# Start-up of the gather pipeline: three plain fills, table joining moved to GpSimd and direct loads, first-fill schedule and linear-term gathers

A Trainium2 kernel in raw Bass, reviewed for correctness before it was run.

## The reference

~~~python
import numpy as np
import jax
import jax.numpy as jnp
def _softmax(x, axis=-1):
    return jax.nn.softmax(x, axis=axis)
def _gelu(x):
    return jax.nn.gelu(x, approximate=True)
def _silu(x):
    return jax.nn.silu(x)
def _sigmoid(x):
    return jax.nn.sigmoid(x)
def _layernorm(x, axis=-1, eps=1e-05):
    m = jnp.mean(x, axis=axis, keepdims=True)
    v = jnp.var(x, axis=axis, keepdims=True)
    return (x - m) / jnp.sqrt(v + eps)
def _scatter_add(tgt, idx, src, axis=0):
    return tgt.at[idx].add(src)
def _segment_sum(src, seg, n):
    return jax.ops.segment_sum(src, seg, n)
kernel_name = 'mk_rec_standalone_d1_rec_r8_4e0ca1'
def setup_inputs(seed: int=0):
    np.random.seed(seed)
    _w = jnp.asarray
    def _rec_inputs():
        import jax
        import jax.numpy as jnp
        _rk = jax.random.key(seed)
        r_x = jnp.stack([jax.random.randint(jax.random.fold_in(jax.random.fold_in(_rk, 1), 0), (2048,), 72, 99964, jnp.int32), jax.random.randint(jax.random.fold_in(jax.random.fold_in(_rk, 1), 1), (2048,), 78, 99917, jnp.int32), jax.random.randint(jax.random.fold_in(jax.random.fold_in(_rk, 1), 2), (2048,), 131, 99898, jnp.int32), jax.random.randint(jax.random.fold_in(jax.random.fold_in(_rk, 1), 3), (2048,), 78, 99862, jnp.int32), jax.random.randint(jax.random.fold_in(jax.random.fold_in(_rk, 1), 4), (2048,), 17, 99945, jnp.int32), jax.random.randint(jax.random.fold_in(jax.random.fold_in(_rk, 1), 5), (2048,), 152, 99949, jnp.int32), jax.random.randint(jax.random.fold_in(jax.random.fold_in(_rk, 1), 6), (2048,), 81, 99775, jnp.int32), jax.random.randint(jax.random.fold_in(jax.random.fold_in(_rk, 1), 7), (2048,), 79, 99885, jnp.int32), jax.random.randint(jax.random.fold_in(jax.random.fold_in(_rk, 1), 8), (2048,), 71, 99987, jnp.int32), jax.random.randint(jax.random.fold_in(jax.random.fold_in(_rk, 1), 9), (2048,), 29, 99954, jnp.int32), jax.random.randint(jax.random.fold_in(jax.random.fold_in(_rk, 1), 10), (2048,), 28, 99945, jnp.int32), jax.random.randint(jax.random.fold_in(jax.random.fold_in(_rk, 1), 11), (2048,), 55, 99939, jnp.int32), jax.random.randint(jax.random.fold_in(jax.random.fold_in(_rk, 1), 12), (2048,), 18, 99907, jnp.int32), jax.random.randint(jax.random.fold_in(jax.random.fold_in(_rk, 1), 13), (2048,), 3, 99946, jnp.int32), jax.random.randint(jax.random.fold_in(jax.random.fold_in(_rk, 1), 14), (2048,), 6, 99946, jnp.int32), jax.random.randint(jax.random.fold_in(jax.random.fold_in(_rk, 1), 15), (2048,), 190, 99935, jnp.int32), jax.random.randint(jax.random.fold_in(jax.random.fold_in(_rk, 1), 16), (2048,), 96, 99865, jnp.int32), jax.random.randint(jax.random.fold_in(jax.random.fold_in(_rk, 1), 17), (2048,), 20, 99964, jnp.int32), jax.random.randint(jax.random.fold_in(jax.random.fold_in(_rk, 1), 18), (2048,), 45, 99917, jnp.int32), jax.random.randint(jax.random.fold_in(jax.random.fold_in(_rk, 1), 19), (2048,), 32, 99942, jnp.int32), jax.random.randint(jax.random.fold_in(jax.random.fold_in(_rk, 1), 20), (2048,), 1, 99938, jnp.int32), jax.random.randint(jax.random.fold_in(jax.random.fold_in(_rk, 1), 21), (2048,), 5, 99978, jnp.int32), jax.random.randint(jax.random.fold_in(jax.random.fold_in(_rk, 1), 22), (2048,), 1, 12483, jnp.int32), jax.random.randint(jax.random.fold_in(jax.random.fold_in(_rk, 1), 23), (2048,), 131, 99973, jnp.int32), jax.random.randint(jax.random.fold_in(jax.random.fold_in(_rk, 1), 24), (2048,), 46, 99986, jnp.int32), jax.random.randint(jax.random.fold_in(jax.random.fold_in(_rk, 1), 25), (2048,), 11, 12488, jnp.int32), jax.random.randint(jax.random.fold_in(jax.random.fold_in(_rk, 1), 26), (2048,), 22, 99973, jnp.int32), jax.random.randint(jax.random.fold_in(jax.random.fold_in(_rk, 1), 27), (2048,), 33, 99714, jnp.int32), jax.random.randint(jax.random.fold_in(jax.random.fold_in(_rk, 1), 28), (2048,), 39, 99987, jnp.int32), jax.random.randint(jax.random.fold_in(jax.random.fold_in(_rk, 1), 29), (2048,), 97, 99990, jnp.int32), jax.random.randint(jax.random.fold_in(jax.random.fold_in(_rk, 1), 30), (2048,), 15, 99971, jnp.int32), jax.random.randint(jax.random.fold_in(jax.random.fold_in(_rk, 1), 31), (2048,), 14, 99990, jnp.int32)], axis=0)
        return r_x
    r_x = _rec_inputs()
    def _L0_rec_setup():
        import jax, jax.numpy as jnp
        import numpy as np
        F = 32
        B = 256
        K = 64
        H = 64
        VOCAB = 12500
        key = jax.random.key(seed)
        ks = jax.random.split(key, 7)
        x = jax.random.randint(ks[0], (F, B), 0, VOCAB)
        emb_v = jax.random.normal(ks[1], (VOCAB, K), jnp.float32) * 0.05
        at_w = jax.random.normal(ks[2], (K, H), jnp.float32) * 0.1
        at_b = jnp.zeros((H,), jnp.float32)
        at_h = jax.random.normal(ks[3], (H, 1), jnp.float32) * 0.1
        p = jax.random.normal(ks[4], (K, 1), jnp.float32) * 0.1
        w0 = jnp.zeros((), jnp.float32)
        w1 = jax.random.normal(ks[5], (VOCAB, 1), jnp.float32) * 0.05
        return {'x': x, 'emb_v': emb_v, 'at_w': at_w, 'at_b': at_b, 'at_h': at_h, 'p': p, 'w0': w0, 'w1': w1}
    _L0_rec_all = _L0_rec_setup()
    _L0_rec_in = {k: v for k, v in _L0_rec_all.items() if k in ('emb_v', 'at_w', 'at_b', 'at_h', 'p', 'w0', 'w1')}
    del _L0_rec_all
    return {'r_x': r_x, 'L0_rec_emb_v': _L0_rec_in['emb_v'], 'L0_rec_at_w': _L0_rec_in['at_w'], 'L0_rec_at_b': _L0_rec_in['at_b'], 'L0_rec_at_h': _L0_rec_in['at_h'], 'L0_rec_p': _L0_rec_in['p'], 'L0_rec_w0': _L0_rec_in['w0'], 'L0_rec_w1': _L0_rec_in['w1']}
def reference(r_x, L0_rec_emb_v, L0_rec_at_w, L0_rec_at_b, L0_rec_at_h, L0_rec_p, L0_rec_w0, L0_rec_w1):
    import jax
    import jax.numpy as jnp
    def _L0_rec_ref(x, emb_v, at_w, at_b, at_h, p, w0, w1):
        import jax, jax.numpy as jnp
        import numpy as np
        F = 32
        B = 256
        K = 64
        H = 64
        VOCAB = 12500
        V = emb_v[x]
        iu, ju = np.triu_indices(F, k=1)
        VV = V[iu] * V[ju]
        hid = jax.nn.relu(jnp.einsum('pbk,kh->pbh', VV, at_w) + at_b)
        score = jnp.einsum('pbh,ho->pbo', hid, at_h)
        pooled = jnp.sum(VV * score, axis=0)
        at_fm_score = pooled @ p
        fm1 = w0 + jnp.sum(w1[x], axis=0)
        logit = at_fm_score + fm1
        prob = jax.nn.sigmoid(logit)
        return prob
    y = _L0_rec_ref(r_x, L0_rec_emb_v, L0_rec_at_w, L0_rec_at_b, L0_rec_at_h, L0_rec_p, L0_rec_w0, L0_rec_w1)
    return y
_drawn_inputs = setup_inputs
def setup_inputs(seed=0):
    import zlib
    import numpy as np
    out = dict(_drawn_inputs(seed))
    spreads = {'L0_rec_at_b': (0.0, 0.8)}
    factors = {'L0_rec_emb_v': 5.784,
     'L0_rec_at_w': 8.0,
     'L0_rec_at_h': 8.0,
     'L0_rec_p': 7.795,
     'L0_rec_w1': 7.883}
    for name, (base, spread) in spreads.items():
        noise = np.random.default_rng([zlib.crc32(name.encode()), seed]).standard_normal(out[name].shape)
        drawn = base * np.exp(spread * noise) if base else spread * noise
        out[name] = jnp.asarray(drawn.astype(out[name].dtype))
    for name, factor in factors.items():
        out[name] = (out[name] * factor).astype(out[name].dtype)
    return out
~~~

## The kernel before

This version passed the check below.

~~~python
from contextlib import ExitStack
import concourse.bass as bass
from concourse import mybir
FIELDS, BATCH, EMB, HID, VOCAB = 32, 2048, 64, 64, 12500
QUARTERS = 4
NB = BATCH // QUARTERS
NM = NB // QUARTERS
FILL_M = 4
FILLS = NM // FILL_M
GROUP = FILL_M * QUARTERS
TILES = 2 * FILL_M
GATHERS = 2 * TILES
STEPS = FIELDS // 4
ROUNDS = 2 * STEPS
COLS = GROUP * FIELDS
ORDER = [(s, g) for s in range(STEPS) for g in range(2)]
FIRST_ORDER = [(s, g) for g in range(2) for s in range(STEPS // 2)] + ORDER[ROUNDS // 2:]
TURN_BEFORE = 8
SCORED_AFTER = {3: (-1, (6, 7)), 7: (0, (0, 1)), 11: (0, (2, 3)), 15: (0, (4, 5))}
LAST_STEPS = (6, 7)
X_SLOTS, H_SLOTS, Z_SLOTS = 4, 4, 3
ROW = EMB + 1
EMB_AT, W1_AT = (1, 0), (0, EMB)
JOINT = EMB + 2
RUN = 8
CHUNKS = VOCAB // (128 * RUN)
MAIN = 128 * RUN * CHUNKS
TAIL_RUN = 4
TAIL = (VOCAB - MAIN) // TAIL_RUN
HALF_CHUNKS = ((0, CHUNKS // 2), (CHUNKS // 2, CHUNKS))
def segments(s):
    n = FIELDS - 1 - 2 * s
    return [(s, FIELDS - n, n, 0), (STEPS * 2 - 1 - s, n, FIELDS - n, GROUP * n)]
def z_slot(r):
    return (r if r < TURN_BEFORE else r + 1) % Z_SLOTS
TURN_SLOT = TURN_BEFORE % Z_SLOTS
def z_before(r):
    if r == 2:
        return -3
    if r < 2:
        return r - 2
    return r - 2 if TURN_BEFORE <= r < TURN_BEFORE + 2 else r - 3
def afm_kernel(nc, r_x, emb_v, at_w, at_b, at_h, p, w0, w1, out):
    fp32, bf16 = mybir.dt.float32, mybir.dt.bfloat16
    int32, uint32 = mybir.dt.int32, mybir.dt.uint32
    ALU = mybir.AluOpType
    ACT = mybir.ActivationFunctionType
    AX = mybir.AxisListType
    table = nc.dram_tensor("table", (VOCAB, JOINT), fp32, kind="Internal").ap()
    ctx = ExitStack()
    with ctx:
        def sb(name, shape, dt=fp32):
            return ctx.enter_context(nc.sbuf_tensor(name, shape, dt))
        def ps(name, shape):
            return ctx.enter_context(nc.psum_tensor(name, shape, fp32))
        def sem(name):
            return ctx.enter_context(nc.semaphore(name))
        w_sb = sb("w_sb", [128, HID])
        bias = sb("bias", [128, 1])
        hcol = sb("hcol", [128, 1])
        pcol = sb("pcol", [128, 1])
        pmask = sb("pmask", [128, 2])
        w0_sb = sb("w0_sb", [QUARTERS, 1])
        ident = sb("ident", [128, 128])
        score_w = sb("score_w", [128, FIELDS // 2, FIELDS])
        zeros = sb("zeros", [128, COLS], bf16)
        upper = sb("upper", [128, FIELDS])
        jrow_i = sb("jrow_i", [128, FIELDS], int32)
        prow_i = sb("prow_i", [128, 1], int32)
        bits_i = sb("bits_i", [128, 4], int32)
        row_i = sb("row_i", [128, 1])
        row_q = sb("row_q", [128, 1])
        pick_Q = sb("pick_Q", [128, QUARTERS])
        pick = sb("pick", [128, QUARTERS, 2 * QUARTERS - 1])
        idx_raw = sb("idx_raw", [128, NB], int32)
        idx = sb("idx", [128, NB], uint32)
        joint_idx = sb("joint_idx", [128, NB], uint32)
        idx_stage = [sb(f"idx_stage{i}", [128, QUARTERS, FILL_M], uint32) for i in range(2)]
        raw = sb("raw", [128, CHUNKS, RUN, EMB])
        raw_w1 = sb("raw_w1", [128, CHUNKS, RUN])
        joined = sb("joined", [128, CHUNKS, RUN, JOINT])
        tail = sb("tail", [TAIL, TAIL_RUN, JOINT])
        tail_w1 = sb("tail_w1", [TAIL, TAIL_RUN])
        rows = [sb(f"rows{i}", [128, TILES, 2, ROW]) for i in range(2)]
        V = [sb(f"V{i}", [128, 2 * GROUP, FIELDS]) for i in range(2)]
        pV = sb("pV", [128, 2 * GROUP, 2, 2, FIELDS // 2])
        X = sb("X", [128, X_SLOTS, 2, 2 * COLS])
        H = sb("H", [128, H_SLOTS, 2, 2 * COLS])
        gram = [sb(f"gram{i}", [128, GROUP, FIELDS]) for i in range(2)]
        prod = sb("prod", [128, GROUP, FIELDS])
        idx_wrap, idx_sum = [z[:, :, :].rearrange("p b j -> p (b j)") for z in (gram[0], prod)]
        part = sb("part", [128, FILLS * GROUP])
        w1_all = sb("w1_all", [128, QUARTERS, NM])
        y_sb = sb("y_sb", [QUARTERS, QUARTERS, NM])
        warm = sb("warm", [QUARTERS, 1])
        Z = ps("Z", [128, Z_SLOTS, 2, COLS])
        SG = [ps(f"SG{i}", [128, GROUP, FIELDS]) for i in range(2)]
        logit = SG[0][0:QUARTERS, :, :].rearrange("a b j -> a (b j)")
        idx_loaded = sem("idx_loaded")
        idx_chain = sem("idx_chain")
        idx_ready = sem("idx_ready")
        idx_staged = sem("idx_staged")
        raw_loaded = [sem(f"raw_loaded{k}") for k in range(2)]
        tail_loaded = sem("tail_loaded")
        tail_joined = sem("tail_joined")
        rows_joined = [sem(f"rows_joined{k}") for k in range(2)]
        table_stored = sem("table_stored")
        small_loaded = sem("small_loaded")
        iotas_ready = sem("iotas_ready")
        mask_chain = sem("mask_chain")
        consts_ready = sem("consts_ready")
        pmask_ready = sem("pmask_ready")
        score_w_cleared = sem("score_w_cleared")
        ident_cleared = sem("ident_cleared")
        ident_ready = sem("ident_ready")
        w1_first = sem("w1_first")
        first_rows = [sem(f"first_rows{g}") for g in range(2)]
        first_turned = sem("first_turned")
        first_v = sem("first_v")
        second_rows = sem("second_rows")
        rows_gathered = [sem(f"rows_gathered{i}") for i in range(2)]
        rows_turned = sem("rows_turned")
        w1_kept = sem("w1_kept")
        v_ready = sem("v_ready")
        pv_ready = sem("pv_ready")
        x_ready = sem("x_ready")
        z_ready = sem("z_ready")
        hid_ready = sem("hid_ready")
        scored = sem("scored")
        gram_ready = sem("gram_ready")
        gram_masked = sem("gram_masked")
        prod_ready = sem("prod_ready")
        part_ready = sem("part_ready")
        sigmoid_loaded = sem("sigmoid_loaded")
        logit_ready = sem("logit_ready")
        y_ready = sem("y_ready")
        y_stored = sem("y_stored")
        block = ctx.enter_context(nc.Block())
        def over_fills(eng, fill):
            fill(0, 0, True, False)
            with eng.Fori(1, FILLS - 2, 2) as t:
                fill(t, 1, False, False)
                fill(t + 1, 0, False, False)
            fill(FILLS - 1, (FILLS - 1) % 2, False, True)
        def gathered(t, parity):
            return 16 * GATHERS // 2 * (t - parity)
        @block.sync
        def _(sp):
            for q in range(QUARTERS):
                sp.dma_start(idx_raw[q * FIELDS:(q + 1) * FIELDS, :],
                             r_x[:, q * NB:(q + 1) * NB]).then_inc(idx_loaded, 16)
            def chunks(dram, c0, c1):
                return dram[0:MAIN, :].rearrange("(c p r) k -> p c r k", p=128, r=RUN)[:, c0:c1, :, :]
            last_rows = [dram[MAIN:VOCAB, :].rearrange("(p r) k -> p r k", r=TAIL_RUN) for dram in (emb_v, table)]
            for k, (c0, c1) in enumerate(HALF_CHUNKS):
                sp.dma_start(raw[:, c0:c1, :, :], chunks(emb_v, c0, c1)).then_inc(raw_loaded[k], 16)
                sp.dma_start(raw_w1[:, c0:c1, :], w1[0:MAIN, :].rearrange("(c p r) o -> p c (r o)", p=128, r=RUN)[:, c0:c1, :]
                             ).then_inc(raw_loaded[k], 16)
            sp.dma_start(tail[:, :, 1:1 + EMB], last_rows[0]).then_inc(tail_loaded, 16)
            sp.dma_start(tail_w1[:, :], w1[MAIN:VOCAB, :].rearrange("(p r) o -> p (r o)", r=TAIL_RUN)).then_inc(tail_loaded, 16)
            for g in range(2):
                sp.wait_ge(first_rows[g], 16 * GATHERS // 2)
            for k, (c0, c1) in enumerate(HALF_CHUNKS):
                sp.wait_ge(rows_joined[k], 3)
                sp.dma_start(chunks(table, c0, c1), joined[:, c0:c1, :, :]).then_inc(table_stored, 16)
            sp.wait_ge(tail_loaded, 32)
            sp.wait_ge(tail_joined, 2)
            sp.dma_start(last_rows[1], tail[:, :, :]).then_inc(table_stored, 16)
            sp.wait_ge(y_ready, 1)
            sp.dma_start(out.rearrange("(q a m) o -> a q (m o)", q=QUARTERS, a=QUARTERS), y_sb[:, :, :]).then_inc(y_stored, 16)
            sp.wait_ge(y_stored, 16)
        @block.gpsimd
        def _(pool):
            nc.gpsimd.iota(prow_i[:, :], pattern=[[0, 1]], base=0, channel_multiplier=1)
            nc.gpsimd.iota(jrow_i[:, :], pattern=[[1, FIELDS]], base=0, channel_multiplier=0).then_inc(iotas_ready, 1)
            nc.gpsimd.memset(ident[:, :], 0.0).then_inc(ident_cleared, 1)
            pool.wait_ge(ident_cleared, 1)
            nc.gpsimd.affine_select(out=ident[:, :], in_=ident[:, :], compare_op=ALU.not_equal, fill=1.0, base=0,
                                    pattern=[[-1, 128]], channel_multiplier=1).then_inc(ident_ready, 1)
            flat = table.rearrange("v (k o) -> (v k) o", o=1)
            def gather(t, parity, source):
                stage = idx_stage[parity]
                joint = source is flat
                nc.gpsimd.tensor_copy(stage[:, :, :],
                                      (joint_idx if joint else idx)[:, :].rearrange("p (a m) -> p a m", a=QUARTERS)[:, :, bass.ds(t * FILL_M, FILL_M)]
                                      ).then_inc(idx_staged, 1)
                pool.wait_ge(idx_staged, t + 1)
                pool.nop(nofuse=True)
                for g in range(2):
                    for m in range(FILL_M):
                        for half in range(2):
                            at = bass.IndirectOffsetOnAxis(ap=stage[:, 2 * half + g, m:m + 1], axis=0)
                            c0, c1 = (0, ROW) if joint else (EMB_AT[half], EMB_AT[half] + EMB)
                            arrived = rows_gathered[parity] if joint else (first_rows[g], second_rows)[t]
                            pool.indirect_dma_start(out=rows[parity][:, g * FILL_M + m, half, c0:c1], out_offset=None,
                                                    in_=source, in_offset=at).then_inc(arrived, 16)
            def gather_w1(t):
                for Q in range(QUARTERS):
                    for n in range(t * FILL_M, (t + 1) * FILL_M):
                        at = bass.IndirectOffsetOnAxis(ap=idx[:, Q * NM + n:Q * NM + n + 1], axis=0)
                        pool.indirect_dma_start(out=w1_all[:, Q, n:n + 1], out_offset=None, in_=w1,
                                                in_offset=at).then_inc(w1_first, 16)
            def refill(t, parity):
                pool.wait_ge(rows_turned, t - 2)
                pool.wait_ge(w1_kept, 2 * (t - 3))
                gather(t, parity, flat)
            pool.wait_ge(idx_ready, 1)
            gather(0, 0, emb_v)
            pool.wait_ge(idx_ready, 2)
            gather(1, 1, emb_v)
            pool.wait_ge(first_turned, 2)
            pool.wait_ge(idx_ready, 4)
            pool.wait_ge(table_stored, 16 * 3)
            gather(2, 0, flat)
            pool.wait_ge(rows_turned, 1)
            gather(3, 1, flat)
            with pool.Fori(4, FILLS - 1, 2) as t:
                refill(t, 0)
                refill(t + 1, 1)
            gather_w1(0)
            gather_w1(1)
        @block.vector
        def _(dve):
            dve.wait_ge(idx_loaded, 16 * QUARTERS)
            for k, (m0, m1) in enumerate(((0, FILL_M), (FILL_M, NM))):
                raws, wrap, total, ok = [z[:, :].rearrange("p (a m) -> p a m", a=QUARTERS)[:, :, m0:m1]
                                         for z in (idx_raw, idx_wrap, idx_sum, idx)]
                nc.vector.tensor_scalar(wrap, raws, 0.0, float(VOCAB), ALU.is_lt, ALU.mult).then_inc(idx_chain, 1)
                dve.wait_ge(idx_chain, 2 * k + 1)
                nc.vector.tensor_tensor(total, raws, wrap, ALU.add).then_inc(idx_chain, 1)
                dve.wait_ge(idx_chain, 2 * k + 2)
                nc.vector.tensor_scalar(ok, total, 0.0, float(VOCAB - 1), ALU.max, ALU.min).then_inc(idx_ready, 1)
            dve.wait_ge(idx_ready, 2)
            for half in range(2):
                cols = slice(half * 2 * NM, (half + 1) * 2 * NM)
                nc.vector.tensor_scalar(joint_idx[:, cols], idx[:, cols], float(JOINT), float(half), ALU.mult, ALU.add
                                        ).then_inc(idx_ready, 1)
            nc.vector.memset(zeros[:, :], 0.0)
            nc.vector.memset(score_w[:, :, :], 0.0).then_inc(score_w_cleared, 1)
            nc.vector.memset(pick[:, :, :], 0.0).then_inc(mask_chain, 1)
            dve.wait_ge(iotas_ready, 1)
            dve.wait_ge(mask_chain, 1)
            for Q in range(QUARTERS):
                nc.vector.memset(pick[32 * Q:32 * Q + 32, Q, QUARTERS - 1:QUARTERS], 1.0)
            nc.vector.tensor_scalar(bits_i[:, 0:1], prow_i[:, :], 15, 1, ALU.bitwise_and, ALU.logical_shift_left)
            nc.vector.tensor_scalar(bits_i[:, 1:2], prow_i[:, :], 4, 1, ALU.logical_shift_right, ALU.bitwise_and)
            nc.vector.tensor_scalar(bits_i[:, 2:3], prow_i[:, :], 4, 2, ALU.logical_shift_right, ALU.bitwise_and)
            nc.vector.tensor_scalar(bits_i[:, 3:4], prow_i[:, :], 6, None, ALU.logical_shift_right).then_inc(mask_chain, 1)
            dve.wait_ge(mask_chain, 2)
            nc.vector.tensor_tensor(row_i[:, :], bits_i[:, 0:1], bits_i[:, 1:2], ALU.add)
            nc.vector.tensor_tensor(row_q[:, :], bits_i[:, 2:3], bits_i[:, 3:4], ALU.add).then_inc(mask_chain, 1)
            dve.wait_ge(mask_chain, 3)
            nc.vector.tensor_scalar(upper[:, :], jrow_i[:, :], row_i[:, :], None, ALU.is_gt)
            nc.vector.tensor_scalar(pick_Q[:, :], jrow_i[:, 0:QUARTERS], row_q[:, :], None, ALU.is_equal).then_inc(mask_chain, 1)
            nc.vector.memset(pmask[:, :], 0.0).then_inc(mask_chain, 1)
            dve.wait_ge(small_loaded, 16 * 9)
            dve.wait_ge(score_w_cleared, 1)
            for half in range(2):
                rng = slice(64 * half, 64 * half + 64)
                for slot in range(FIELDS // 2):
                    c = half * (FIELDS // 2) + slot
                    last = nc.vector.tensor_copy(score_w[rng, slot, c:c + 1], hcol[rng, :])
            last.then_inc(consts_ready, 1)
            dve.wait_ge(mask_chain, 5)
            for half in range(2):
                rng = slice(64 * half, 64 * half + 64)
                last = nc.vector.tensor_copy(pmask[rng, half:half + 1], pcol[rng, :])
            last.then_inc(pmask_ready, 1)
            def mask_gram(t, parity):
                dve.wait_ge(gram_ready, t + 1)
                shape = [128, GROUP, FIELDS - 1]
                nc.vector.tensor_tensor(gram[parity][:, :, 1:FIELDS], SG[parity][:, :, 1:FIELDS],
                                        upper[:, 1:FIELDS].unsqueeze(1).to_broadcast(shape), ALU.mult
                                        ).then_inc(gram_masked, 1)
            def weigh(t, parity):
                dve.wait_ge(gram_masked, t + 1)
                dve.wait_ge(scored, STEPS * (t + 1))
                nc.vector.tensor_tensor(prod[:, :, 1:FIELDS], SG[parity][:, :, 1:FIELDS], gram[parity][:, :, 1:FIELDS],
                                        ALU.mult).then_inc(prod_ready, 1)
            def sum_pairs(t):
                dve.wait_ge(prod_ready, t + 1)
                nc.vector.tensor_reduce(part[:, bass.ds(t * GROUP, GROUP)], prod[:, :, 1:FIELDS], AX.X, ALU.add
                                        ).then_inc(part_ready, 1)
            def join(k):
                c0, c1 = HALF_CHUNKS[k]
                dve.wait_ge(raw_loaded[k], 32)
                for c in (0, 1 + EMB):
                    nc.vector.tensor_copy(joined[:, c0:c1, :, c], raw_w1[:, c0:c1, :]).then_inc(rows_joined[k], 1)
                nc.vector.tensor_copy(joined[:, c0:c1, :, 1:1 + EMB], raw[:, c0:c1, :, :]).then_inc(rows_joined[k], 1)
            def products(t, parity, first, last):
                if not first:
                    dve.wait_ge(v_ready, t)
                for r, (s, g) in enumerate(FIRST_ORDER if first else ORDER):
                    if first and r in (0, STEPS // 2):
                        dve.wait_ge(first_v, g + 1)
                    if r == 8:
                        mask_gram(t, parity)
                    if r == 10 and not first:
                        weigh(t - 1, 1 - parity)
                    if r == 12 and not first:
                        sum_pairs(t - 1)
                    if not first:
                        dve.wait_ge(z_ready, ROUNDS * t + r - 2 * X_SLOTS + 1)
                    elif s >= X_SLOTS:
                        dve.wait_ge(z_ready, FIRST_ORDER.index((s - X_SLOTS, g)) + 1)
                    for slot, j0, nj, c0 in segments(s):
                        shape = [128, 2, GROUP, nj]
                        b0, x0 = g * GROUP, g * COLS + c0
                        vj = V[parity][:, b0:b0 + GROUP, j0:FIELDS].unsqueeze(1).to_broadcast(shape)
                        vi = V[parity][:, b0:b0 + GROUP, 2 * slot:2 * slot + 2].rearrange("p b c -> p c b")
                        xo = X[:, s % X_SLOTS, :, x0:x0 + GROUP * nj].rearrange("p c (b j) -> p c b j", j=nj)
                        last_one = nc.vector.tensor_tensor(xo, vj, vi.unsqueeze(3).to_broadcast(shape), ALU.mult)
                    last_one.then_inc(x_ready, 1)
            join(0)
            over_fills(dve, products)
            weigh(FILLS - 1, (FILLS - 1) % 2)
            sum_pairs(FILLS - 1)
        @block.scalar
        def _(act):
            def keep_v(t, parity, slot, first):
                act.wait_ge(rows_turned, t)
                if not first:
                    act.wait_ge(x_ready, ROUNDS * (t - 1))
                    act.wait_ge(gram_ready, t - 1)
                nc.scalar.copy(V[parity][:, :, :], Z[:, slot, :, :].rearrange("p g (b f) -> p (g b) f", f=FIELDS)
                               ).then_inc(v_ready, 1)
            def keep_pv(t, parity, half):
                if isinstance(t, int) and t == 0:
                    act.wait_ge(first_v, 2)
                    act.wait_ge(pmask_ready, 1)
                else:
                    act.wait_ge(v_ready, t)
                    act.wait_ge(gram_ready, t)
                nc.scalar.activation(pV[:, :, half, :, :], V[parity][:, :, :].rearrange("p b (i c) -> p b c i", c=2),
                                     ACT.Copy, scale=pmask[:, half:half + 1]).then_inc(pv_ready, 1)
            def join(k):
                c0, c1 = HALF_CHUNKS[k]
                act.wait_ge(raw_loaded[k], 32)
                for c in (0, 1 + EMB):
                    nc.scalar.copy(joined[:, c0:c1, :, c], raw_w1[:, c0:c1, :]).then_inc(rows_joined[k], 1)
                nc.scalar.copy(joined[:, c0:c1, :, 1:1 + EMB], raw[:, c0:c1, :, :]).then_inc(rows_joined[k], 1)
            def keep_w1(t, parity):
                for half in range(2):
                    src = rows[parity][:, :, half, W1_AT[half]].rearrange("p (g m) -> p g m", g=2)
                    nc.scalar.copy(w1_all[:, 2 * half:2 * half + 2, bass.ds(t * FILL_M, FILL_M)], src
                                   ).then_inc(w1_kept, 1)
            for half in range(2):
                lo, hi = half * 64, half * 64 + 64
                nc.scalar.dma_start(pcol[lo:hi, :], p).then_inc(small_loaded, 16)
                nc.scalar.dma_start(bias[lo:hi, :], at_b.rearrange("(h o) -> h o", o=1)).then_inc(small_loaded, 16)
                nc.scalar.dma_start(hcol[lo:hi, :], at_h).then_inc(small_loaded, 16)
            nc.scalar.dma_start(w0_sb[:, :], w0.to_broadcast([QUARTERS, 1])).then_inc(small_loaded, 16)
            for half in range(2):
                nc.scalar.dma_start(w_sb[64 * half:64 * half + 64, :], at_w).then_inc(small_loaded, 16)
            act.wait_ge(small_loaded, 16 * 9)
            nc.scalar.activation(warm[:, :], w0_sb[:, :], ACT.Sigmoid).then_inc(sigmoid_loaded, 1)
            def first_keep_v(g):
                act.wait_ge(first_turned, g + 1)
                nc.scalar.copy(V[0][:, g * GROUP:(g + 1) * GROUP, :], SG[1][:, :, :]).then_inc(first_v, 1)
            join(1)
            act.wait_ge(tail_loaded, 32)
            for c in (0, 1 + EMB):
                nc.scalar.copy(tail[:, :, c], tail_w1[:, :]).then_inc(tail_joined, 1)
            first_keep_v(0)
            def relus(t, parity, first, last):
                for r in range(ROUNDS):
                    if not last:
                        if r == 8:
                            keep_v(t + 1, 1 - parity, TURN_SLOT, first)
                        if r == 10:
                            keep_pv(t + 1, 1 - parity, 0)
                        if r == 12 and not first:
                            keep_w1(t + 1, 1 - parity)
                        if r == 14:
                            keep_pv(t + 1, 1 - parity, 1)
                    if first and r == STEPS // 2:
                        first_keep_v(1)
                        for half in range(2):
                            keep_pv(0, 0, half)
                    act.wait_ge(z_ready, ROUNDS * t + r + 1)
                    s, g = (FIRST_ORDER if first else ORDER)[r]
                    if g == 0 and (not first or s >= H_SLOTS):
                        act.wait_ge(scored, STEPS * t + s - H_SLOTS + 1)
                    nc.scalar.activation(H[:, s % H_SLOTS, :, COLS * g:COLS * g + COLS], Z[:, z_slot(r), :, :], ACT.Relu,
                                         bias=bias[:, 0:1]).then_inc(hid_ready, 1)
            over_fills(act, relus)
            act.wait_ge(logit_ready, 1)
            nc.scalar.activation(y_sb[:, :, :].rearrange("a q m -> a m q"), logit.rearrange("a (m q) -> a m q", q=QUARTERS),
                                 ACT.Sigmoid, bias=w0_sb[:, 0:1]).then_inc(y_ready, 1)
        @block.tensor
        def _(pe):
            def turn(t, parity):
                if isinstance(t, int) and t == 1:
                    pe.wait_ge(second_rows, 16 * GATHERS)
                else:
                    pe.wait_ge(rows_gathered[parity], gathered(t, parity))
                embs = rows[parity][:, :, :, :].rearrange("p t h k -> p t (h k)")
                for g in range(2):
                    for m in range(FILL_M):
                        last = nc.tensor.transpose(Z[:, TURN_SLOT, g, 128 * m:128 * m + 128],
                                                   embs[:, g * FILL_M + m, 1:1 + 2 * EMB], ident[:, :])
                last.then_inc(rows_turned, 1)
            def first_turn(g):
                pe.wait_ge(first_rows[g], 16 * GATHERS // 2)
                if g == 1:
                    pe.wait_ge(first_v, 1)
                embs = rows[0][:, :, :, :].rearrange("p t h k -> p t (h k)")
                banked = SG[1][:, :, :].rearrange("p b f -> p (b f)")
                for m in range(FILL_M):
                    last = nc.tensor.transpose(banked[:, 128 * m:128 * m + 128],
                                               embs[:, g * FILL_M + m, 1:1 + 2 * EMB], ident[:, :])
                last.then_inc(first_turned, 1)
            def keep_busy(n):
                for _ in range(n):
                    nc.tensor.matmul(SG[0][0:32, :, :], zeros[:, 0:32], zeros[:, :].rearrange("p (b j) -> p b j", j=FIELDS),
                                     start=True, stop=True)
            def hidden(t, r, first, last):
                pe.wait_ge(x_ready, ROUNDS * t + r + 1)
                if r == TURN_BEFORE + 2 and not last:
                    pe.wait_ge(v_ready, t + 1)
                elif not first or r >= Z_SLOTS:
                    pe.wait_ge(hid_ready, ROUNDS * t + z_before(r) + 1)
                pe.nop(nofuse=True)
                s, g = (FIRST_ORDER if first else ORDER)[r]
                for half in range(2):
                    k = slice(64 * half, 64 * half + 64)
                    for par in range(2):
                        done = nc.tensor.matmul(Z[64 * par:64 * par + 64, z_slot(r), half, :], w_sb[k, :],
                                                X[k, s % X_SLOTS, par, COLS * g:COLS * g + COLS], start=True, stop=True)
                done.then_inc(z_ready, 1)
            def scores(t, parity, s):
                order = FIRST_ORDER if isinstance(t, int) and t == 0 else ORDER
                pe.wait_ge(hid_ready, ROUNDS * t + order.index((s, 1)) + 1)
                if s == 0:
                    pe.wait_ge(gram_masked, t + 1)
                for slot, j0, nj, c0 in segments(s):
                    for g in range(2):
                        for half in range(2):
                            at = 32 * (2 * g + half)
                            hid = H[:, s % H_SLOTS, half, g * COLS + c0:g * COLS + c0 + GROUP * nj]
                            last = nc.tensor.matmul(SG[parity][at:at + 32, :, j0:FIELDS], score_w[:, slot, :],
                                                    hid.rearrange("p (b j) -> p b j", j=nj),
                                                    start=(s == 0 and c0 == 0), stop=(s == STEPS - 1 and c0 > 0),
                                                    skip_group_check=True)
                last.then_inc(scored, 1)
            def grams(t, parity):
                pe.wait_ge(pv_ready, 2 * t + 2)
                if not (isinstance(t, int) and t <= 1):
                    pe.wait_ge(prod_ready, t - 1)
                for b in range(GROUP):
                    for g in range(2):
                        for half in range(2):
                            at = 32 * (2 * g + half)
                            last = nc.tensor.matmul(SG[parity][at:at + 32, b, :],
                                                    pV[:, g * GROUP + b, half, :, :].rearrange("p c i -> p (c i)"),
                                                    V[parity][:, g * GROUP + b, :], start=(b == 0), stop=(b == GROUP - 1),
                                                    skip_group_check=True)
                last.then_inc(gram_ready, 1)
            pe.wait_ge(ident_ready, 1)
            pe.wait_ge(consts_ready, 1)
            pe.wait_ge(small_loaded, 16 * 9)
            first_turn(0)
            keep_busy(8)
            def products(t, parity, first, last):
                for r in range(ROUNDS):
                    if r == TURN_BEFORE and not last:
                        pe.wait_ge(hid_ready, ROUNDS * t + TURN_BEFORE - Z_SLOTS + 1)
                        turn(t + 1, 1 - parity)
                    hidden(t, r, first, last)
                    if first and r == 3:
                        first_turn(1)
                    if first and r == 5:
                        grams(0, 0)
                    if r in SCORED_AFTER:
                        back, steps = SCORED_AFTER[r]
                        for s in steps:
                            if back == 0:
                                scores(t, parity, s)
                            elif not first:
                                scores(t - 1, 1 - parity, s)
                    if r == ROUNDS - 1 and not last:
                        grams(t + 1, 1 - parity)
            def linear_term():
                pe.wait_ge(prod_ready, FILLS - 1)
                pe.wait_ge(w1_first, 2 * 16 * GATHERS)
                pe.wait_ge(w1_kept, 2 * (FILLS - 2))
                by_q = logit.rearrange("a (m q) -> a q m", q=QUARTERS)
                for q in range(QUARTERS):
                    for Q in range(QUARTERS):
                        nc.tensor.matmul(by_q[:, q, :], pick[:, q, QUARTERS - 1 - Q:2 * QUARTERS - 1 - Q],
                                         w1_all[:, Q, :], start=(q == 0 and Q == 0), stop=False,
                                         skip_group_check=True)
            over_fills(pe, products)
            linear_term()
            for s in LAST_STEPS:
                scores(FILLS - 1, (FILLS - 1) % 2, s)
            for done, c0, c1 in ((FILLS - 1, 0, GROUP * (FILLS - 1)), (FILLS, GROUP * (FILLS - 1), GROUP * FILLS)):
                pe.wait_ge(part_ready, done)
                last = nc.tensor.matmul(logit[:, c0:c1], pick_Q[:, :], part[:, c0:c1],
                                        start=False, stop=True, skip_group_check=True)
            last.then_inc(logit_ready, 1)
_INS = ["r_x", "L0_rec_emb_v", "L0_rec_at_w", "L0_rec_at_b", "L0_rec_at_h", "L0_rec_p", "L0_rec_w0", "L0_rec_w1"]
def kernel(**inputs):
    import numpy as _np
    import concourse.bacc as _bacc
    from concourse import mybir as _mybir
    from concourse.bass_utils import run_bass_kernel_spmd as _run
    nc = _bacc.Bacc("TRN2", target_bir_lowering=False, num_devices=1)
    arrays, args = {}, []
    for name in _INS:
        a = _np.ascontiguousarray(inputs[name])
        if a.ndim == 0:
            a = a.reshape(1, 1)
        arrays[f"in_{name}_dram"] = a
        args.append(nc.dram_tensor(f"in_{name}_dram", a.shape, _mybir.dt.from_np(a.dtype), kind="ExternalInput").ap())
    out = nc.dram_tensor("out_dram", (BATCH, 1), _mybir.dt.float32, kind="ExternalOutput").ap()
    afm_kernel(nc, *args, out)
    r = _run(nc, [arrays], core_ids=[0])
    return r.results[0]["out_dram"]
~~~

## The change

The change takes the building of the joint embedding/w1 table off VectorE and ScalarE. Embedding rows are loaded straight into `joined`, GpSimd inserts the w1 columns, and fills 0 to 2 gather directly from `emb_v`, so the table is needed only from fill 3. The w1 values of those three fills come from single-column gathers spread over the later fills, with the unused w1 columns of `rows[0]` cleared first. The staged index copies disappear because the GpSimd loop is unrolled, and the turn of fill 1 moves to the end of the first fill.

~~~diff
--- before.py
+++ after.py
@@ -1,4 +1,5 @@
+import itertools
 from contextlib import ExitStack
 import concourse.bass as bass
 from concourse import mybir
 FIELDS, BATCH, EMB, HID, VOCAB = 32, 2048, 64, 64, 12500
@@ -26,8 +27,9 @@
 CHUNKS = VOCAB // (128 * RUN)
 MAIN = 128 * RUN * CHUNKS
 TAIL_RUN = 4
 TAIL = (VOCAB - MAIN) // TAIL_RUN
+PLAIN_FILLS = 3
 HALF_CHUNKS = ((0, CHUNKS // 2), (CHUNKS // 2, CHUNKS))
 def segments(s):
     n = FIELDS - 1 - 2 * s
     return [(s, FIELDS - n, n, 0), (STEPS * 2 - 1 - s, n, FIELDS - n, GROUP * n)]
@@ -74,10 +76,8 @@
         pick = sb("pick", [128, QUARTERS, 2 * QUARTERS - 1])
         idx_raw = sb("idx_raw", [128, NB], int32)
         idx = sb("idx", [128, NB], uint32)
         joint_idx = sb("joint_idx", [128, NB], uint32)
-        idx_stage = [sb(f"idx_stage{i}", [128, QUARTERS, FILL_M], uint32) for i in range(2)]
-        raw = sb("raw", [128, CHUNKS, RUN, EMB])
         raw_w1 = sb("raw_w1", [128, CHUNKS, RUN])
         joined = sb("joined", [128, CHUNKS, RUN, JOINT])
         tail = sb("tail", [TAIL, TAIL_RUN, JOINT])
         tail_w1 = sb("tail_w1", [TAIL, TAIL_RUN])
@@ -98,13 +98,13 @@
         logit = SG[0][0:QUARTERS, :, :].rearrange("a b j -> a (b j)")
         idx_loaded = sem("idx_loaded")
         idx_chain = sem("idx_chain")
         idx_ready = sem("idx_ready")
-        idx_staged = sem("idx_staged")
-        raw_loaded = [sem(f"raw_loaded{k}") for k in range(2)]
+        w1_loaded = sem("w1_loaded")
+        joined_loaded = [sem(f"joined_loaded{k}") for k in range(2)]
         tail_loaded = sem("tail_loaded")
-        tail_joined = sem("tail_joined")
-        rows_joined = [sem(f"rows_joined{k}") for k in range(2)]
+        w1_joined = sem("w1_joined")
+        w1_cleared = sem("w1_cleared")
         table_stored = sem("table_stored")
         small_loaded = sem("small_loaded")
         iotas_ready = sem("iotas_ready")
         mask_chain = sem("mask_chain")
@@ -151,22 +151,22 @@
                              r_x[:, q * NB:(q + 1) * NB]).then_inc(idx_loaded, 16)
             def chunks(dram, c0, c1):
                 return dram[0:MAIN, :].rearrange("(c p r) k -> p c r k", p=128, r=RUN)[:, c0:c1, :, :]
             last_rows = [dram[MAIN:VOCAB, :].rearrange("(p r) k -> p r k", r=TAIL_RUN) for dram in (emb_v, table)]
-            for k, (c0, c1) in enumerate(HALF_CHUNKS):
-                sp.dma_start(raw[:, c0:c1, :, :], chunks(emb_v, c0, c1)).then_inc(raw_loaded[k], 16)
-                sp.dma_start(raw_w1[:, c0:c1, :], w1[0:MAIN, :].rearrange("(c p r) o -> p c (r o)", p=128, r=RUN)[:, c0:c1, :]
-                             ).then_inc(raw_loaded[k], 16)
-            sp.dma_start(tail[:, :, 1:1 + EMB], last_rows[0]).then_inc(tail_loaded, 16)
-            sp.dma_start(tail_w1[:, :], w1[MAIN:VOCAB, :].rearrange("(p r) o -> p (r o)", r=TAIL_RUN)).then_inc(tail_loaded, 16)
+            sp.dma_start(raw_w1[:, :, :], w1[0:MAIN, :].rearrange("(c p r) o -> p c (r o)", p=128, r=RUN)).then_inc(w1_loaded, 16)
+            sp.dma_start(tail_w1[:, :], w1[MAIN:VOCAB, :].rearrange("(p r) o -> p (r o)", r=TAIL_RUN)).then_inc(w1_loaded, 16)
             for g in range(2):
                 sp.wait_ge(first_rows[g], 16 * GATHERS // 2)
+            sp.dma_start(tail[:, :, 1:1 + EMB], last_rows[0]).then_inc(tail_loaded, 16)
             for k, (c0, c1) in enumerate(HALF_CHUNKS):
-                sp.wait_ge(rows_joined[k], 3)
+                for c in range(c0, c1):
+                    sp.dma_start(joined[:, c, :, 1:1 + EMB], chunks(emb_v, c, c + 1)[:, 0, :, :]).then_inc(joined_loaded[k], 16)
+            sp.wait_ge(w1_joined, 4)
+            sp.wait_ge(tail_loaded, 16)
+            sp.dma_start(last_rows[1], tail[:, :, :]).then_inc(table_stored, 16)
+            for k, (c0, c1) in enumerate(HALF_CHUNKS):
+                sp.wait_ge(joined_loaded[k], 16 * (c1 - c0))
                 sp.dma_start(chunks(table, c0, c1), joined[:, c0:c1, :, :]).then_inc(table_stored, 16)
-            sp.wait_ge(tail_loaded, 32)
-            sp.wait_ge(tail_joined, 2)
-            sp.dma_start(last_rows[1], tail[:, :, :]).then_inc(table_stored, 16)
             sp.wait_ge(y_ready, 1)
             sp.dma_start(out.rearrange("(q a m) o -> a q (m o)", q=QUARTERS, a=QUARTERS), y_sb[:, :, :]).then_inc(y_stored, 16)
             sp.wait_ge(y_stored, 16)
         @block.gpsimd
@@ -177,49 +177,49 @@
             pool.wait_ge(ident_cleared, 1)
             nc.gpsimd.affine_select(out=ident[:, :], in_=ident[:, :], compare_op=ALU.not_equal, fill=1.0, base=0,
                                     pattern=[[-1, 128]], channel_multiplier=1).then_inc(ident_ready, 1)
             flat = table.rearrange("v (k o) -> (v k) o", o=1)
-            def gather(t, parity, source):
-                stage = idx_stage[parity]
-                joint = source is flat
-                nc.gpsimd.tensor_copy(stage[:, :, :],
-                                      (joint_idx if joint else idx)[:, :].rearrange("p (a m) -> p a m", a=QUARTERS)[:, :, bass.ds(t * FILL_M, FILL_M)]
-                                      ).then_inc(idx_staged, 1)
-                pool.wait_ge(idx_staged, t + 1)
-                pool.nop(nofuse=True)
+            def gather(t):
+                joint = t >= PLAIN_FILLS
+                source, at_rows = (flat, joint_idx) if joint else (emb_v, idx)
                 for g in range(2):
                     for m in range(FILL_M):
                         for half in range(2):
-                            at = bass.IndirectOffsetOnAxis(ap=stage[:, 2 * half + g, m:m + 1], axis=0)
+                            col = (2 * half + g) * NM + t * FILL_M + m
                             c0, c1 = (0, ROW) if joint else (EMB_AT[half], EMB_AT[half] + EMB)
-                            arrived = rows_gathered[parity] if joint else (first_rows[g], second_rows)[t]
-                            pool.indirect_dma_start(out=rows[parity][:, g * FILL_M + m, half, c0:c1], out_offset=None,
-                                                    in_=source, in_offset=at).then_inc(arrived, 16)
-            def gather_w1(t):
-                for Q in range(QUARTERS):
-                    for n in range(t * FILL_M, (t + 1) * FILL_M):
-                        at = bass.IndirectOffsetOnAxis(ap=idx[:, Q * NM + n:Q * NM + n + 1], axis=0)
-                        pool.indirect_dma_start(out=w1_all[:, Q, n:n + 1], out_offset=None, in_=w1,
-                                                in_offset=at).then_inc(w1_first, 16)
-            def refill(t, parity):
+                            arrived = first_rows[g] if t == 0 else second_rows if t == 1 else rows_gathered[t % 2]
+                            pool.indirect_dma_start(out=rows[t % 2][:, g * FILL_M + m, half, c0:c1], out_offset=None,
+                                                    in_=source,
+                                                    in_offset=bass.IndirectOffsetOnAxis(ap=at_rows[:, col:col + 1], axis=0)
+                                                    ).then_inc(arrived, 16)
+            plain_w1 = iter([(Q, n) for n in range(PLAIN_FILLS * FILL_M) for Q in range(QUARTERS)])
+            def gather_w1(k):
+                for Q, n in itertools.islice(plain_w1, k):
+                    at = bass.IndirectOffsetOnAxis(ap=idx[:, Q * NM + n:Q * NM + n + 1], axis=0)
+                    pool.indirect_dma_start(out=w1_all[:, Q, n:n + 1], out_offset=None, in_=w1,
+                                            in_offset=at).then_inc(w1_first, 16)
+            for half in range(2):
+                nc.gpsimd.memset(rows[0][:, :, half, W1_AT[half]], 0.0).then_inc(w1_cleared, 1)
+            pool.wait_ge(idx_ready, 1)
+            gather(0)
+            pool.wait_ge(w1_loaded, 32)
+            for c in (0, 1 + EMB):
+                nc.gpsimd.tensor_copy(joined[:, :, :, c], raw_w1[:, :, :]).then_inc(w1_joined, 1)
+                nc.gpsimd.tensor_copy(tail[:, :, c], tail_w1[:, :]).then_inc(w1_joined, 1)
+            pool.wait_ge(idx_ready, 2)
+            gather(1)
+            pool.wait_ge(first_turned, 2)
+            gather(2)
+            pool.wait_ge(rows_turned, 1)
+            pool.wait_ge(idx_ready, 4)
+            pool.wait_ge(table_stored, 16 * 3)
+            gather(3)
+            for t in range(4, FILLS):
                 pool.wait_ge(rows_turned, t - 2)
                 pool.wait_ge(w1_kept, 2 * (t - 3))
-                gather(t, parity, flat)
-            pool.wait_ge(idx_ready, 1)
-            gather(0, 0, emb_v)
-            pool.wait_ge(idx_ready, 2)
-            gather(1, 1, emb_v)
-            pool.wait_ge(first_turned, 2)
-            pool.wait_ge(idx_ready, 4)
-            pool.wait_ge(table_stored, 16 * 3)
-            gather(2, 0, flat)
-            pool.wait_ge(rows_turned, 1)
-            gather(3, 1, flat)
-            with pool.Fori(4, FILLS - 1, 2) as t:
-                refill(t, 0)
-                refill(t + 1, 1)
-            gather_w1(0)
-            gather_w1(1)
+                gather(t)
+                gather_w1(1)
+            gather_w1(PLAIN_FILLS * GATHERS)
         @block.vector
         def _(dve):
             dve.wait_ge(idx_loaded, 16 * QUARTERS)
             for k, (m0, m1) in enumerate(((0, FILL_M), (FILL_M, NM))):
@@ -280,14 +280,8 @@
             def sum_pairs(t):
                 dve.wait_ge(prod_ready, t + 1)
                 nc.vector.tensor_reduce(part[:, bass.ds(t * GROUP, GROUP)], prod[:, :, 1:FIELDS], AX.X, ALU.add
                                         ).then_inc(part_ready, 1)
-            def join(k):
-                c0, c1 = HALF_CHUNKS[k]
-                dve.wait_ge(raw_loaded[k], 32)
-                for c in (0, 1 + EMB):
-                    nc.vector.tensor_copy(joined[:, c0:c1, :, c], raw_w1[:, c0:c1, :]).then_inc(rows_joined[k], 1)
-                nc.vector.tensor_copy(joined[:, c0:c1, :, 1:1 + EMB], raw[:, c0:c1, :, :]).then_inc(rows_joined[k], 1)
             def products(t, parity, first, last):
                 if not first:
                     dve.wait_ge(v_ready, t)
                 for r, (s, g) in enumerate(FIRST_ORDER if first else ORDER):
@@ -310,20 +304,19 @@
                         vi = V[parity][:, b0:b0 + GROUP, 2 * slot:2 * slot + 2].rearrange("p b c -> p c b")
                         xo = X[:, s % X_SLOTS, :, x0:x0 + GROUP * nj].rearrange("p c (b j) -> p c b j", j=nj)
                         last_one = nc.vector.tensor_tensor(xo, vj, vi.unsqueeze(3).to_broadcast(shape), ALU.mult)
                     last_one.then_inc(x_ready, 1)
-            join(0)
             over_fills(dve, products)
             weigh(FILLS - 1, (FILLS - 1) % 2)
             sum_pairs(FILLS - 1)
         @block.scalar
         def _(act):
-            def keep_v(t, parity, slot, first):
+            def keep_v(t, parity):
                 act.wait_ge(rows_turned, t)
-                if not first:
+                if not (isinstance(t, int) and t == 1):
                     act.wait_ge(x_ready, ROUNDS * (t - 1))
                     act.wait_ge(gram_ready, t - 1)
-                nc.scalar.copy(V[parity][:, :, :], Z[:, slot, :, :].rearrange("p g (b f) -> p (g b) f", f=FIELDS)
+                nc.scalar.copy(V[parity][:, :, :], Z[:, TURN_SLOT, :, :].rearrange("p g (b f) -> p (g b) f", f=FIELDS)
                                ).then_inc(v_ready, 1)
             def keep_pv(t, parity, half):
                 if isinstance(t, int) and t == 0:
                     act.wait_ge(first_v, 2)
@@ -332,14 +325,8 @@
                     act.wait_ge(v_ready, t)
                     act.wait_ge(gram_ready, t)
                 nc.scalar.activation(pV[:, :, half, :, :], V[parity][:, :, :].rearrange("p b (i c) -> p b c i", c=2),
                                      ACT.Copy, scale=pmask[:, half:half + 1]).then_inc(pv_ready, 1)
-            def join(k):
-                c0, c1 = HALF_CHUNKS[k]
-                act.wait_ge(raw_loaded[k], 32)
-                for c in (0, 1 + EMB):
-                    nc.scalar.copy(joined[:, c0:c1, :, c], raw_w1[:, c0:c1, :]).then_inc(rows_joined[k], 1)
-                nc.scalar.copy(joined[:, c0:c1, :, 1:1 + EMB], raw[:, c0:c1, :, :]).then_inc(rows_joined[k], 1)
             def keep_w1(t, parity):
                 for half in range(2):
                     src = rows[parity][:, :, half, W1_AT[half]].rearrange("p (g m) -> p g m", g=2)
                     nc.scalar.copy(w1_all[:, 2 * half:2 * half + 2, bass.ds(t * FILL_M, FILL_M)], src
@@ -356,21 +343,17 @@
             nc.scalar.activation(warm[:, :], w0_sb[:, :], ACT.Sigmoid).then_inc(sigmoid_loaded, 1)
             def first_keep_v(g):
                 act.wait_ge(first_turned, g + 1)
                 nc.scalar.copy(V[0][:, g * GROUP:(g + 1) * GROUP, :], SG[1][:, :, :]).then_inc(first_v, 1)
-            join(1)
-            act.wait_ge(tail_loaded, 32)
-            for c in (0, 1 + EMB):
-                nc.scalar.copy(tail[:, :, c], tail_w1[:, :]).then_inc(tail_joined, 1)
             first_keep_v(0)
             def relus(t, parity, first, last):
                 for r in range(ROUNDS):
-                    if not last:
+                    if not last and not first:
                         if r == 8:
-                            keep_v(t + 1, 1 - parity, TURN_SLOT, first)
+                            keep_v(t + 1, 1 - parity)
                         if r == 10:
                             keep_pv(t + 1, 1 - parity, 0)
-                        if r == 12 and not first:
+                        if r == 12:
                             keep_w1(t + 1, 1 - parity)
                         if r == 14:
                             keep_pv(t + 1, 1 - parity, 1)
                     if first and r == STEPS // 2:
@@ -382,8 +365,12 @@
                     if g == 0 and (not first or s >= H_SLOTS):
                         act.wait_ge(scored, STEPS * t + s - H_SLOTS + 1)
                     nc.scalar.activation(H[:, s % H_SLOTS, :, COLS * g:COLS * g + COLS], Z[:, z_slot(r), :, :], ACT.Relu,
                                          bias=bias[:, 0:1]).then_inc(hid_ready, 1)
+                if first:
+                    keep_v(1, 1)
+                    for half in range(2):
+                        keep_pv(1, 1, half)
             over_fills(act, relus)
             act.wait_ge(logit_ready, 1)
             nc.scalar.activation(y_sb[:, :, :].rearrange("a q m -> a m q"), logit.rearrange("a (m q) -> a m q", q=QUARTERS),
                                  ACT.Sigmoid, bias=w0_sb[:, 0:1]).then_inc(y_ready, 1)
@@ -415,9 +402,9 @@
                     nc.tensor.matmul(SG[0][0:32, :, :], zeros[:, 0:32], zeros[:, :].rearrange("p (b j) -> p b j", j=FIELDS),
                                      start=True, stop=True)
             def hidden(t, r, first, last):
                 pe.wait_ge(x_ready, ROUNDS * t + r + 1)
-                if r == TURN_BEFORE + 2 and not last:
+                if r == TURN_BEFORE + 2 and not first and not last:
                     pe.wait_ge(v_ready, t + 1)
                 elif not first or r >= Z_SLOTS:
                     pe.wait_ge(hid_ready, ROUNDS * t + z_before(r) + 1)
                 pe.nop(nofuse=True)
@@ -462,16 +449,19 @@
             first_turn(0)
             keep_busy(8)
             def products(t, parity, first, last):
                 for r in range(ROUNDS):
-                    if r == TURN_BEFORE and not last:
+                    if r == TURN_BEFORE and not first and not last:
                         pe.wait_ge(hid_ready, ROUNDS * t + TURN_BEFORE - Z_SLOTS + 1)
                         turn(t + 1, 1 - parity)
                     hidden(t, r, first, last)
                     if first and r == 3:
                         first_turn(1)
                     if first and r == 5:
                         grams(0, 0)
+                    if first and r == ROUNDS - 1:
+                        pe.wait_ge(hid_ready, ROUNDS - 2)
+                        turn(1, 1)
                     if r in SCORED_AFTER:
                         back, steps = SCORED_AFTER[r]
                         for s in steps:
                             if back == 0:
@@ -481,9 +471,9 @@
                     if r == ROUNDS - 1 and not last:
                         grams(t + 1, 1 - parity)
             def linear_term():
                 pe.wait_ge(prod_ready, FILLS - 1)
-                pe.wait_ge(w1_first, 2 * 16 * GATHERS)
+                pe.wait_ge(w1_first, PLAIN_FILLS * 16 * GATHERS)
                 pe.wait_ge(w1_kept, 2 * (FILLS - 2))
                 by_q = logit.rearrange("a (m q) -> a q m", q=QUARTERS)
                 for q in range(QUARTERS):
                     for Q in range(QUARTERS):
~~~

## The check

The check is the build for the chip, then a run in the instruction-level simulator with its race detector on. The run must end, and the outputs must be finite and agree with the reference within bounds. The ways it can end:

A. it passes
B. a data race: two accesses to the same memory (SBUF, PSUM or DRAM) that nothing orders, a PSUM bank conflict among them
C. a semaphore race: a wait that different increments can meet, or an increment or clear that is not ordered with a wait and can change what the wait sees
D. deadlock or hang: instructions wait on each other for ever, whether the build finds the cycle, the simulator stops, or the run times out
E. NaN or inf turns up in an output or on the way
F. wrong values: finite, but they differ from the reference by more than the check allows
G. a read of memory that was never written or still holds another tile's data, or an access out of bounds
H. the build refuses the kernel: no space, an operand or instruction that the hardware rules do not allow, or a check of the builder such as low-precision accumulation
I. the chip stops the program with an error

## The review, before the run

**Least trusted place: the cleared w1 columns of `rows[0]`.**
- Fills 0 and 2 write only 64 of the 65 columns per half, so no gather before fill 4 writes the w1 column.
- In fill 1, ScalarE still runs `keep_w1(t + 1, 1 - parity)` at r = 12, so it reads `rows[0][:, :, half, W1_AT[half]]`. The bytes it reads come from the new GpSimd memset with `.then_inc(w1_cleared, 1)`.
- No engine waits on `w1_cleared`.

Indirect paths from the memset to that read:
- The later GpSimd copies raise `w1_joined`, and in-order completion covers the memset. Only SP waits on it. It then flows through `table_stored` to `gather(3)` and `turn(3)`, which PE runs in fill 2. That is too late for a read in fill 1.
- ScalarE's waits lead through `rows_turned` 2 to `turn(2)`, to `rows_gathered[0]` at 256, and to the DMAs of `gather(2)`. These are tied to the memset only by GpSimd program order. No wait on any GpSimd compute semaphore stands between the memset and them.
- The earlier code did not rely on such order: it put `wait_ge(idx_staged, ...)` between a GpSimd copy and the DMA using it. The Trainium skill's PSUM page says that a sequencer waits for dispatch of earlier work, not for its completion.

In time the memset is far ahead, so values would be right. A detector that demands a semaphore edge reports a race. One that counts program order into a GpSimd DMA as an edge accepts it. Nothing in the code closes this.

**Checked and found safe**
- Memset against `gather(4)`, which overwrites the column: ordered through `w1_joined`, SP and `table_stored` 48.
- `w1_all` columns 8 to 11: `keep_w1(2)` writes zeros, then plain gathers overwrite them. The loop t = 4..31 consumes 28 of 48 items, and n = 8 starts at item 32. Those DMAs therefore follow the t = 31 wait `w1_kept >= 56`.
- Counts: `w1_first` is 48 × 16 = 768 = `PLAIN_FILLS * 16 * GATHERS`. `w1_kept` ends at 60. `joined_loaded[k]` is 6 × 16. `table_stored` is 48. `w1_loaded` is 32. `w1_joined` is 4.
- `rows_gathered`: t = 2 and t = 3 each wait for 256, and the next refill of that buffer follows its turn.
- Row reuse: `gather(2)` waits `first_turned` 2, `gather(3)` waits `rows_turned` 1, and later gathers wait on both the turn and `w1_kept`.
- Indices: `gather(0)` uses columns 0 to 3 of each quarter, which `idx_ready` 1 covers. Fills 1 and 2 follow 2, and joint gathers follow 4.
- `joined` and `tail`: GpSimd writes columns 0 and 65 while DMAs write 1 to 64, so the bytes are disjoint. Stores wait for both sides. The chunk load is [128, 8, 64] on each side.
- Z slot 2 in fill 0: r = 10 now waits hid_ready 8, and the previous user was r = 5. `turn(1, 1)` waits 14, which covers r = 13. In fill 1, r = 2 has only a count of 14 for the slot itself. However, `x_ready` 19 depends on `v_ready` 1, and `grams(1, 1)` already waited for `pv_ready` 4.
- Deadlock: hid_ready 14 needs scored 3, reached after r = 11. `second_rows` needs nothing from the late first fill. ScalarE then gets `rows_turned` 1 and supplies `pv_ready` 4. Fill 1's first ReLU needs scored 5, issued before `grams(1, 1)`.
- PSUM: `turn(1, 1)` uses slot 2 while ScalarE reads slots 0 and 1, so the banks differ.
- Space: `raw` and the staging tiles are gone, and the semaphore count falls.
- Numerics: the arithmetic is unchanged.

Every other suspicion is closed by a wait. The clearing memset has an increment but no consumer before its cross-engine read.

Chances: A 37%, B 51%, C 3%, D 2%, E 1%, F 2%, G 2%, H 2%, I 0%.

Forecast: B

## The result

The version failed with a data race.

~~~text
RaceCondition: Single-core race (core 0)
READ(rows0) without proper synchronization with prior op WRITE(rows0) which is Pool instruction #10, but this READ is only synchronized with Pool instructions through #9.
Prior Instruction I-92 :  PL Memset out=[dt.float32@rows0_set:[[1040, 128], [130, 8]]] mode=Const constant=0  update:S[w1_cleared]++1
Current Instruction I-2371 : ACT TensorCopy out=[dt.float32@w1_all_set:R[Activation_tmp_2376][[512, 128], [128, 2], [1, 4]]] in=[dt.float32@rows0_set:[[1040, 128], [130, 8]]]  update:S[w1_kept]++1
~~~

## The repair

A later version passed the same check. Against the failing version:

~~~diff
--- before.py
+++ after.py
@@ -340,6 +340,7 @@
             for half in range(2):
                 nc.scalar.dma_start(w_sb[64 * half:64 * half + 64, :], at_w).then_inc(small_loaded, 16)
             act.wait_ge(small_loaded, 16 * 9)
+            act.wait_ge(w1_cleared, 2)
             nc.scalar.activation(warm[:, :], w0_sb[:, :], ACT.Sigmoid).then_inc(sigmoid_loaded, 1)
             def first_keep_v(g):
                 act.wait_ge(first_turned, g + 1)
~~~

## Why

**The fault.** `PLAIN_FILLS = 3` makes fill 2 gather from `emb_v`, which writes 64 of the 65 columns per half. Before the change, fill 2 gathered whole 65-column rows from `flat`, so the DMA itself wrote the w1 column that `keep_w1` reads. Now those columns of `rows[0]` are supplied by a GpSimd memset:

`nc.gpsimd.memset(rows[0][:, :, half, W1_AT[half]], 0.0).then_inc(w1_cleared, 1)`

The increment is there, but no engine waits on `w1_cleared`.

**The reader.** ScalarE runs `keep_w1(t + 1, 1 - parity)` at `r == 12`. The loop's first call is `fill(t, 1, False, False)` with t = 1, so this copies the w1 columns of `rows[0]` for fill 2. The patterns in the message match. One partition row of `rows0` is 8 · 2 · 65 = 1040 elements, and the step between tiles is 2 · 65 = 130, with 8 tiles. The message does not print the trip. The first one follows from the code, because by the next read of this buffer `gather(4)` has overwritten the columns, and its DMAs are ordered.

**Why nothing else ordered the two.**
- ScalarE reaches this read through `rows_turned` 2, which depends on `turn(2, 0)`, which waits on `rows_gathered[0]`. That semaphore is raised by the DMAs of `gather(2)`. GpSimd issued them after the memset, but no wait on a GpSimd compute semaphore stands between.
- The message shows that the detector does not count this issue order as completion of the memset. It calls the memset Pool instruction #10 and finds the read ordered only through #9.
- The compute instruction just before the memset is the `affine_select` that raises `ident_ready`. PE waits on that and ScalarE waits on PE, so #9 fits it. This is an inference, since the message does not name #9.
- The later copies that raise `w1_joined` would cover the memset. Only SP waits on them. The chain then runs through `table_stored`, `gather(3)` and `turn(3, 1)`, which PE issues in fill 2, after the read in fill 1.

**The repair.** One line, `act.wait_ge(w1_cleared, 2)`, goes into the ScalarE stream before the warm-up Sigmoid. Each of the two memsets adds 1 and nothing else touches the semaphore, so a count of 2 means both halves are cleared. Every `keep_w1` follows in the same stream. This is a real edge from the writes to the read, so it cures the ordering and does not merely hide it.

It cannot close a cycle. Before the memsets GpSimd waits only on its own `ident_cleared`. Everything ScalarE has done before the wait is issue its small DMAs and wait for them.

The place is not special: any point before the first `keep_w1` should do (not run). The Sigmoid has no need of the wait.

**What had no part in it.** The repair leaves the direct loads into `joined`, the GpSimd w1 copies, the spread `gather_w1` calls, the moved turn of fill 1 and every other count as they were. That version passed, so none of these needed a change. The run does not show whether the second memset would have been reported too, since the check stopped at the first race.

## On a chip

Probably no harm to the output: whatever the early read puts in `w1_all` columns 8 to 11 is overwritten by plain w1 gathers, issued after the `w1_kept` wait of t = 31, before `linear_term` reads them. The memset also stands near the start of the GpSimd stream, while the read comes in ScalarE's fill 1. This rests on the code; no chip run is shown.

## The review in hindsight

The review was right on letter and place. Its deciding step was to find that "No engine waits on `w1_cleared`". It then followed indirect routes to the read in fill 1 and found the remaining tie to be GpSimd program order into a DMA. It also rejected the `w1_joined` route as "too late for a read in fill 1". The message agrees: the read is ordered through #9, one short of the memset.

What the review could not settle was whether the detector accepts program order into a GpSimd DMA, and it left A at 37%. Its best evidence was in the code: the earlier version put `pool.wait_ge(idx_staged, t + 1)` between a GpSimd copy and the DMAs that used it. The run settled the point for this detector.

Where it discussed the race, it said that "values would be right" because the memset is early. Its own line on `w1_all` columns 8 to 11 gave the firmer reason: the copied values are overwritten before use.

## What to carry to other kernels

When a change adds a semaphore, search for its wait; an increment that no engine consumes orders nothing. When a memset takes over bytes that a DMA used to write, the old wait on the DMA's semaphore does not by itself cover the memset, even if the same engine issued that DMA later. Trace the read back through real semaphore edges, and check that a covering chain arrives before the first read.
